# A change to a kernel

A Trainium2 kernel in raw Bass. Each change is traced through the code before it is run; then its result is given, and at the end why.

## The inputs

The reference program's inputs, by name, type and shape:

~~~text
x: float32 [4, 2048, 512]
ctx_1024: float32 [4, 154, 512]
g_xattn: float32 [1]
g_ffn: float32 [1]
L0_xattn_Wq: float32 [512, 512]
L0_xattn_Wk: float32 [512, 512]
L0_xattn_Wv: float32 [512, 512]
L0_xattn_Wo: float32 [512, 512]
L0_ffn_W_r: float32 [512, 512]
L0_ffn_W_k: float32 [512, 512]
L0_ffn_W_v: float32 [512, 512]
L0_ffn_mu_r: float32 [512]
L0_ffn_mu_k: float32 [512]
~~~

## The kernel

This version passes the check below. Parts that the changes do not touch are left out, as marked.

~~~python
from contextlib import ExitStack
import concourse.bass as bass
from concourse import mybir
F32 = mybir.dt.float32
F32R = mybir.dt.float32r
F16 = mybir.dt.float16
ALU = mybir.AluOpType
ACT = mybir.ActivationFunctionType
AX = mybir.AxisListType
HI, LO = 0, 1
PRODUCTS = ((HI, HI), (HI, LO), (LO, HI))
def flamingo_block(nc, x, ctx_columns, g_xattn, g_ffn, Wq, Wk, Wv, Wo, W_r, W_k, W_v, mu_r, mu_k, out):
    B, T, D = x.shape
    H = 16
    DH = D // H
    P = 128
    C = D // P
    G = H // 4
    N = 512
    TT = N // P
    BLOCKS = B * T // N
    PER_BATCH = T // N
    S = 154
# ... lines 24 to 26 left out
    EPS = 1e-5
# ... lines 28 to 34 left out
    xt_scratch = nc.dram_tensor("xt_scratch", [2, P, N // TAIL, 2 * TAIL], F32, kind="Internal").ap()
    vt_scratch = nc.dram_tensor("vt_scratch", [B, TAIL, 2, D], F16, kind="Internal").ap()
    with ExitStack() as ctx:
        def sb(name, shape, dt):
            return ctx.enter_context(nc.sbuf_tensor(name, shape, dt))
        def psum(name):
            return ctx.enter_context(nc.psum_tensor(name, [P, 512], F32))
        def sem(name):
            return ctx.enter_context(nc.semaphore(name))
        def as_loaded(name):
            with nc.sbuf_tensor(f"{name}_loaded", [P, 2, C, N], F32) as whole:
                return whole[:, LO, :, :]
        def parts(name):
            return as_loaded(name), sb(name, [P, 2, C, N], F32R)
        (WqT_loaded, WqT), (WoT_loaded, WoT), (WrT_loaded, WrT), (WkT2_loaded, WkT2), (WvT2_loaded, WvT2) = (
            parts(n) for n in ("WqT", "WoT", "WrT", "WkT2", "WvT2"))
# ... lines 51 to 53 left out
        with nc.sbuf_tensor("x2_before", [P, C * N], F32), nc.sbuf_tensor("x2", [P, C, N + 1], F32) as x2:
            pass
        buf2 = sb("buf2", [P, 2, C, N], F32R)
        sb("x2_end", [P, 2 * C], F32)
        buf3_loaded, buf3 = parts("buf3")
        buf4 = sb("buf4", [P, 2, C, N], F32R)
        k_all = sb("k_all", [P, G, S], F32R)
        k_low = sb("k_low", [P, G, P], F32R)
        k_tail = sb("k_tail", [P, 2, G, 4, TAIL], F32R)
        v_main = sb("v_main", [P, 2, D], F16)
        v_tail = sb("v_tail", [P, 2, G, 4, TAIL], F16)
        ones_main = sb("ones_main", [P, DH], F16)
        ones_tail = sb("ones_tail", [P, 4, DH], F16)
        xa = sb("xa", [P, TT, D], F32)
        x1 = sb("x1", [P, TT, D], F32)
        pq = sb("pq", [P, 5, 2, N], F16)
        place = sb("place", [P, 8, N], F32)
        mm = sb("mm", [P, TT, P], F32)
        mT = sb("mT", [P, N], F32R)
        tail_rows = sb("tail_rows", [P, B], F32)
        ident = sb("ident", [P, P], F32)
        negsel = sb("negsel", [P, G, P], F32R)
        mask = sb("mask", [P, 1], F32)
        minus_half = sb("minus_half", [P, 1], F32)
        flag = sb("flag", [P, BLOCKS], F32)
        carry = sb("carry", [P, C], F32)
        mu = sb("mu", [P, 2, C], F32)
# ... lines 81 to 86 stand in the diff
        nm = sb("nm", [P, 2, TT], F32)
        nb = sb("nb", [P, 2, TT], F32)
        eps = sb("eps", [P, 1], F32)
        recip = sb("recip", [P, N // 32], F32)
        k2 = (place[:, 0, :], place[:, 1, :])
# ... lines 92 to 94 left out
        diff = place[:, 4:8, :]
# ... lines 96 to 102 left out
        k2_end = [place[:, c % 2, N // 2 * (c // 2):N // 2 * (c // 2 + 1)] for c in range(C)]
        th_end = [buf3_loaded[:, t, :] for t in range(TT)]
        s_bank = [psum(f"s_bank{n}") for n in range(4)]
        o_bank, d_bank = psum("o_bank"), psum("d_bank")
        g_bank = [psum(f"g_bank{n}") for n in range(2)]
# ... lines 108 to 128 left out
        x1_loaded = [sem(f"x1_loaded{t}") for t in range(TT)]
        out_stored = [sem(f"out_stored{t}") for t in range(TT)]
        bn_ready, mean_ready, var_eps_ready, rstd_ready, norm_ready = (
            [sem(f"{n}{which}") for which in (1, 2)]
            for n in ("bn_ready", "mean_ready", "var_eps_ready", "rstd_ready", "norm_ready"))
# ... lines 134 to 142 left out
        reduced = sem("reduced")
# ... lines 144 to 147 left out
        d_turned, recip_ready, recip_spread, attn32_ready = (
            sem(n) for n in ("d_turned", "recip_ready", "recip_spread", "attn32_ready"))
        attn_hi, attn_lo = sem("attn_hi"), sem("attn_lo")
        wo_done, x1_ready = sem("wo_done"), sem("x1_ready")
        x2_done, x2_ready = sem("x2_done"), sem("x2_ready")
# ... lines 153 to 158 stand in the diff
        xk_lo, xr_lo = sem("xk_lo"), sem("xr_lo")
        k_done, k2_ready, k2_hi, k2_lo = (sem(n) for n in ("k_done", "k2_ready", "k2_hi", "k2_lo"))
        relu_ready = [sem("relu01_ready"), sem("relu23_ready")]
        out_last = sem("out_last")
        r_done, th_ready, v_done, u_ready, out_ready = (sem(n) for n in ("r_done", "th_ready", "v_done", "u_ready", "out_ready"))
        SCORE_UNITS = G * 5
        score_bank = [s_bank[n % 4] for _ in range(G) for n in range(5)]
        ROUNDS = [[(g, t) for t in range(3)] for g in range(3)] + [[(g, 3) for g in range(3)], [(3, t) for t in range(3)], [(3, 3)]]
        MAX_UNITS = 4 * len(ROUNDS)
        LAST = BLOCKS - 1
        xT_bank = [d_bank, s_bank[1], s_bank[2], s_bank[3]]
# ... lines 170 to 173 left out
        K_BANK = R_BANK = V_BANK = WO_BANK = [g_bank[n] for n in (0, 1, 0, 1)]
        HALF = N // 2
        K_END = s_bank[0:2] + s_bank[3:4] + g_bank[0:1]
        R_END = [g_bank[1], d_bank, g_bank[1], d_bank]
        V_END = [s_bank[2], o_bank, s_bank[0], s_bank[1]]
# ... lines 179 to 184 stand in the diff
        late = ((Wo, WoT, WoT_loaded), (W_k, WkT2, WkT2_loaded), (W_v, WvT2, WvT2_loaded), (W_r, WrT, WrT_loaded))
        weights = early + late
        gate_of = {len(early): gate[:, 2:3], len(early) + 2: gate[:, 3:4]}
        EARLY_UNITS, ALL_UNITS = C * len(early), C * len(weights)
        def units(n):
            return range(C * n, C * n + C)
        ctx_loaded_at, ctx_parts = (buf3_loaded, xnT_loaded), (buf3, xnT)
        TILES, FIRST_TILE = (2, 3), (0, 2)
# ... lines 193 to 196 left out
        kv_bank = s_bank[0:3] + s_bank[0:1] + [o_bank, d_bank] + [g_bank[n % 2] for n in range(7)]
        k_stage = place[:, 0:3, :].rearrange("p a n -> p (a n)").bitcast(F32R).rearrange("p (h s n) -> p h s n", h=2, s=2)
        first_keys = x1[:, :, :].bitcast(F32R).rearrange("p a n -> p (a n)").rearrange("p (s g n) -> p s g n", s=2, g=G)
# ... lines 200 to 213 left out
        def half(h):
            return slice(HALF * h, HALF * h + HALF)
        def halves(h):
            return LAST * C + C * h
# ... lines 218 to 223 left out
        def _(sp):
            def load_weight(u, signal):
                sp.dma_start(w_loaded(u), weights[u // C][0][P * (u % C):P * (u % C) + P, :]).then_inc(signal, 16)
            def load_ctx(item):
                first, last = P * FIRST_TILE[item], P * (FIRST_TILE[item] + TILES[item])
                sp.dma_start(ctx_loaded_at[item][:, :, 0:last - first],
                             ctx_columns[:, first:last].rearrange("(c p) n -> p c n", p=P)).then_inc(ctx_loaded[item], 16)
# ... lines 231 to 274 left out
            def load_x1(i, t):
                sp.dma_start(x1[:, t, :], x_tiles[i, t]).then_inc(x1_loaded[t], 16)
# ... lines 277 to 292 left out
            def store_out(i, t):
                sp.wait_ge(out_ready, i * TT + t + 1)
                sp.dma_start(out_tiles[i, t], x1[:, t, :] if t < TT - 1 else kept).then_inc(out_stored[t], 16)
            def keep_x1(i):
                later(sp, out_stored[TT - 1], 16 * i)
                sp.wait_ge(xn2_last, i + 1)
                sp.dma_start(kept, x1[:, TT - 1, :]).then_inc(x1_kept, 16)
# ... lines 300 to 369 left out
            with sp.Fori(1, BLOCKS - 1) as i:
                step(i, True, True)
            step(BLOCKS - 1, True, False)
            for t in range(TT - 1):
                store_out(BLOCKS - 1, t)
            sp.wait_ge(out_last, 1)
            sp.dma_start(out_tiles[BLOCKS - 1, TT - 1], kept).then_inc(out_stored[TT - 1], 16)
            for t in range(TT):
                sp.wait_ge(out_stored[t], 16 * BLOCKS)
        @block.gpsimd
        def _(pool):
# ... lines 381 to 406 left out
            link(nc.gpsimd.memset(eps[:, :], EPS))
            pool.wait_ge(ident_ready, 1)
            link(nc.gpsimd.memset(flag[:, 0:BLOCKS:PER_BATCH], 0.0))
            link(nc.gpsimd.memset(carry[:, :], 0.0))
            link(nc.gpsimd.memset(mm[:, :, :], 0.0))
            link(nc.gpsimd.memset(k_tail[:].bitcast(F32), 0.0))
            nc.gpsimd.memset(v_tail[:, :, :, :, :], 0.0).then_inc(consts_ready, 1)
# ... lines 414 to 422 stand in the diff
                pool.wait_ge(rstd_ready[which], n)
                nc.gpsimd.tensor_tensor(nb[:, which, t:t + 1], nm[:, which, t:t + 1], rstd[:, which, t:t + 1], ALU.mult).then_inc(norm_ready[which], 1)
            def first_column(i):
                later(pool, r_done, i * TT)
                later(pool, carry_ready, i)
                nc.gpsimd.tensor_tensor(x2[:, :, 0], carry[:, :], flag[:, bass.ds(i, 1)].to_broadcast([P, C]), ALU.mult).then_inc(x2_first, 1)
            def difference(i, t):
                pool.wait_ge(x2_ready, i * TT + t + 1)
# ... lines 431 to 433 left out
                tokens, before = slice(1 + P * t, 1 + P * t + P), slice(P * t, P * t + P)
                nc.gpsimd.tensor_tensor(diff[:, :, before], x2[:, :, tokens], x2[:, :, before], ALU.subtract).then_inc(diff_ready, 1)
            def xT_low_half(i, h, part):
                chunks, n = slice(2 * part, 2 * part + 2), i * TT + 2 * h + part + 1
# ... lines 438 to 443 stand in the diff
            def k2_square(i, c):
                wait_relu(pool, i, c)
                nc.gpsimd.tensor_tensor(k2[c % 2], k2[c % 2], k2[c % 2], ALU.mult).then_inc(k2_ready, 1)
            def k2_low(i, c):
                pool.wait_ge(k2_hi, i * C + c + 1)
                nc.gpsimd.tensor_tensor(buf1[:, LO, c, :], k2[c % 2], buf1[:, HI, c, :].bitcast(F32), ALU.subtract).then_inc(k2_lo, 1)
            def attn_low(i, g):
                pool.wait_ge(attn_hi, i * G + g + 1)
                nc.gpsimd.tensor_tensor(buf3[:, LO, g, :], attn32, buf3[:, HI, g, :].bitcast(F32), ALU.subtract).then_inc(attn_lo, 1)
            def output(i, t):
# ... lines 454 to 456 left out
                rows = x1[:, t, :] if t < TT - 1 else kept
                nc.gpsimd.tensor_tensor(rows, th[t % 2], rows, ALU.add).then_inc(out_ready, 1)
# ... lines 459 to 462 left out
            def ctx_low_later():
                for m in range(TILES[1]):
                    parts, tokens = ctx_parts[1], slice(P * m, P * m + P)
                    pool.wait_ge(ctx_hi, FIRST_TILE[1] + m + 1)
                    nc.gpsimd.tensor_tensor(parts[:, LO, :, tokens], ctx_loaded_at[1][:, :, tokens], parts[:, HI, :, tokens].bitcast(F32),
                                            ALU.subtract).then_inc(ctx_lo_pool, 1)
            def weight_low(some):
                for u in some:
                    pool.wait_ge(w_hi, u + 1)
                    nc.gpsimd.tensor_tensor(w_part(u, LO), w_loaded(u), w_part(u, HI).bitcast(F32), ALU.subtract).then_inc(w_lo_pool, 1)
# ... lines 473 to 479 left out
            for j in range(4):
                rows = slice(DH * j, DH * j + DH)
# ... lines 482 to 495 left out
            def step(i, ffn, pre):
# ... lines 497 to 521 left out
                    return
                norm(1, i, 0)
                norm(1, i, 1)
                difference(i, 0)
                norm(1, i, 2)
# ... lines 527 to 532 stand in the diff
                    output(i - 1, TT - 1)
            step(0, False, True)
            with pool.Fori(1, BLOCKS - 1) as i:
                step(i, True, True)
            step(BLOCKS - 1, True, False)
            output(LAST - 1, TT - 1)
            norm(1, LAST, 0)
            norm(1, LAST, 1)
            difference(LAST, 0)
            norm(1, LAST, 2)
            difference(LAST, 2)
            norm(1, LAST, 3)
            difference(LAST, 3)
            for h in range(2):
                for c in range(C):
                    n = halves(h) + c + 1
                    pool.wait_ge(relu_ready[0], 2 * LAST + C * h + c + 1)
                    nc.gpsimd.tensor_tensor(k2_end[c], k2_end[c], k2_end[c], ALU.mult).then_inc(k2_ready, 1)
                    pool.wait_ge(k2_hi, n)
                    nc.gpsimd.tensor_tensor(buf1[:, LO, c, half(h)], k2_end[c], buf1[:, HI, c, half(h)].bitcast(F32),
                                            ALU.subtract).then_inc(k2_lo, 1)
            for t in range(TT - 1):
                pool.wait_ge(u_ready, LAST * TT + t + 2)
                nc.gpsimd.tensor_tensor(x1[:, t, :], th_end[t], x1[:, t, :], ALU.add).then_inc(out_ready, 1)
        @block.scalar
        def _(act):
# ... lines 559 to 571 left out
            def ctx_high(item):
                act.wait_ge(ctx_loaded[item], 16)
                for m in range(TILES[item]):
                    tokens = slice(P * m, P * m + P)
# ... lines 576 to 606 left out
            def xT_high_half(i, h, part):
                act.wait_ge(xT_loaded[h], (i - 1) * 64)
                chunks = slice(2 * part, 2 * part + 2)
# ... lines 610 to 622 left out
            def q_high(i, g, loop):
                act.wait_ge(q_done, i * G + g + 1)
                if loop:
                    act.wait_ge(scores_done, i * SCORE_UNITS)
                high(buf4[:, HI, g, :], Q_BANK[g][:, :], q_hi)
            def q_copy(i, g, turned):
                if g < 2 and not turned:
                    act.wait_ge(xT_done, i * TT + g + 3)
                elif g >= 2:
                    act.wait_ge(q_lo, i * G + g - 1)
                nc.scalar.activation(q32[g], Q_BANK[g][:, :], ACT.Copy).then_inc(q_copied, 1)
            def q_split(i, g, loop, turned=False):
                q_high(i, g, loop)
                q_copy(i, g, turned)
# ... lines 637 to 661 left out
            def x2_copy(i, t):
# ... lines 663 to 665 left out
                if t < TT - 1:
                    nc.scalar.activation(dst, src, ACT.Copy).then_inc(x2_ready, 1)
                else:
                    nc.scalar.activation(dst[:, 0:2, :], src[:, 0:2, :], ACT.Copy).then_inc(x2_half, 1)
                    nc.scalar.activation(dst[:, 2:4, :], src[:, 2:4, :], ACT.Copy).then_inc(x2_ready, 1)
# ... lines 671 to 675 left out
            def xk_high(i, c):
                mix_high(i, buf3, c, xk_bank, xk_mixed, xk_hi)
# ... lines 678 to 703 left out
            def step(i, ffn, pre):
# ... lines 705 to 762 left out
                for g in range(G - 1):
                    q_split(i + 1, g, True, ffn)
                if not ffn:
                    for n in range(7):
                        act.wait_ge(later_stored[n], LATER_STORES[n])
                for t in range(TT):
# ... lines 769 to 777 stand in the diff
                step(i, True, True)
            step(BLOCKS - 1, True, False)
            def end_high(dst, h, c, mixed_ready, hi_ready):
                act.wait_ge(mixed_ready, halves(h) + c + 1)
                high(dst[:, HI, c, half(h)], MIX_END[c % 2][:, half(h)], hi_ready)
            def end_k_high(h, c):
                end_high(xk_end, h, c, xk_mixed, xk_hi)
            def end_r_high(h, c):
                end_high(xr_end, h, c, xr_mixed, xr_hi)
            def end_relu(h, c):
# ... lines 788 to 790 left out
                nc.scalar.activation(k2_end[c], K_END[c][:, half(h)], ACT.Relu).then_inc(relu_ready[0], 1)
            def end_k2_high(h, c):
                act.wait_ge(k2_ready, halves(h) + c + 1)
                high(buf1[:, HI, c, half(h)], k2_end[c], k2_hi)
            def end_tanh(t):
                act.wait_ge(r_done, LAST * TT + t + 1)
                nc.scalar.activation(th_end[t], R_END[t][:, :], ACT.Tanh, scale=0.5).then_inc(th_ready, 1)
            def end_x2_copy(t):
                act.wait_ge(x2_done, LAST * TT + t + 1)
                later(act, r_done, LAST * TT)
                nc.scalar.activation(x2[:, :, 1 + P * t:1 + P * t + P],
                                     X2_END[t][:, :].rearrange("p (c n) -> p c n", c=C), ACT.Copy).then_inc(x2_ready, 1)
            norm2(LAST, 0, True)
            norm2(LAST, 1, True)
# ... lines 805 to 807 left out
            norm2(LAST, 2, True)
# ... lines 809 to 831 left out
        def _(dve):
            def low(dst, src, hi, done):
                nc.vector.tensor_tensor(dst, src, hi.bitcast(F32), ALU.subtract).then_inc(done, 1)
            dve.wait_ge(heads_ready, 1)
            nc.vector.tensor_copy(negsel[:, :, :].rearrange("p g n -> p (g n)"), place[:, 6, :]).then_inc(dve_small, 1)
            def weight_low(units):
                for u in units:
                    dve.wait_ge(w_hi, u + 1)
                    if u // C in gate_of:
                        nc.vector.scalar_tensor_tensor(w_part(u, LO), w_loaded(u), gate_of[u // C], w_part(u, HI).bitcast(F32),
                                                       ALU.mult, ALU.subtract).then_inc(w_lo, 1)
# ... lines 843 to 849 left out
            def kv_low_part(u):
                dve.wait_ge(kv_hi, u + 1)
                if KV[u] == (0, "v", 0):
                    nc.vector.scalar_tensor_tensor(kv_place(u, LO), kv_product(u), mask[:, :], kv_place(u, HI),
                                                   ALU.mult, ALU.subtract).then_inc(kv_lo, 1)
                elif KV[u][1] == "v":
                    nc.vector.tensor_tensor(kv_place(u, LO), kv_product(u), kv_place(u, HI), ALU.subtract).then_inc(kv_lo, 1)
                else:
                    low(kv_place(u, LO), kv_product(u), kv_place(u, HI), kv_lo)
            def moments(which, i, t, src):
                nc.vector.bn_stats(stats[:, which, t, :], src).then_inc(bn_ready[which], 1)
                dve.wait_ge(bn_ready[which], i * TT + t + 1)
                nc.vector.tensor_scalar(nm[:, which, t:t + 1], stats[:, which, t, 1:2], stats[:, which, t, 4:5], -0.5,
                                        ALU.add, ALU.mult).then_inc(mean_ready[which], 1)
                nc.vector.bn_aggr(mv[:, which, t, :], stats[:, which, t, :]).then_inc(mean_ready[which], 1)
# ... lines 865 to 885 left out
            def xT_low(i, t):
                dve.wait_ge(xT_hi, i * TT + t + 1)
                cols = slice(P * t, P * t + P)
                src = xT_bank[t][:, :].rearrange("p (c n) -> p c n", c=C)
                nc.vector.tensor_tensor(xnT[:, LO, :, cols], src, xnT[:, HI, :, cols].bitcast(F32), ALU.subtract).then_inc(xT_lo, 1)
# ... lines 891 to 894 left out
            def xT_low_part(i):
                dve.wait_ge(xT_hi, i * TT + 3)
                nc.vector.tensor_tensor(xnT_part[LO][:, 0:2, :, 1, :], xnT_loaded_part[:, 0:2, :, 1, :],
                                        xnT_part[HI][:, 0:2, :, 1, :].bitcast(F32), ALU.subtract).then_inc(xT_lo, 1)
            def reduce_max(i, r, heads=range(4)):
                (g, t), pairs = ROUNDS[r][0], len(ROUNDS[r])
                for j in heads:
                    if r == j == 0:
                        later(dve, mT_done, i)
                    dve.wait_ge(max_done, i * MAX_UNITS + 4 * r + j + 1)
                    scores = s_bank[j][:, 0:S * pairs].rearrange("p (n s) -> p n s", n=pairs)
                    column = TAIL * j + g
                    maxima = mm[:, t:t + pairs, column] if ROUNDS[r][-1][1] > t else mm[:, t, column:column + pairs]
                    nc.vector.reduce_max(maxima, scores, AX.X).then_inc(reduced, 1)
            def p_low(i, g, n):
                dve.wait_ge(p_full, i * SCORE_UNITS + 5 * g + n + 1)
                nc.vector.tensor_tensor(pq[:, n, LO, :], score_bank[5 * g + n][:, :], pq[:, n, HI, :], ALU.subtract).then_inc(p_lo, 1)
            def attend(i, g):
# ... lines 913 to 922 left out
                nc.vector.transpose(attn32, recip[:, :, None].to_broadcast([P, N // 32, 32])).then_inc(recip_spread, 1)
                dve.wait_ge(recip_spread, n)
                nc.vector.tensor_tensor(attn32, o_bank[:, :], attn32, ALU.mult).then_inc(attn32_ready, 1)
# ... lines 926 to 929 left out
            def gated(i, t, bank):
                dve.wait_ge(th_ready, i * TT + t + 1)
                dve.wait_ge(v_done, i * TT + t + 1)
                nc.vector.scalar_tensor_tensor(th[t % 2], th[t % 2], 1.0, bank[:, :], ALU.add, ALU.mult).then_inc(u_ready, 1)
            def residual(i, t, whole=True):
                dve.wait_ge(x1_loaded[t], 16 * (i + 1))
                dve.wait_ge(wo_done, i * TT + t + 1)
                nc.vector.tensor_tensor(x1[:, t, :], WO_BANK[t][:, :], x1[:, t, :], ALU.add).then_inc(x1_ready, 1)
                if whole:
                    moments2(i, t)
# ... lines 940 to 965 stand in the diff
                    dve.wait_ge(xk_lo, i * C + c - 1)
                nc.vector.scalar_tensor_tensor(xk_bank[c][:, :], diff[:, c, :], mu[:, 1, c:c + 1], x2[:, c, 0:N], ALU.mult, ALU.add).then_inc(xk_mixed, 1)
            def mix_r(i, c, queries=True):
                if c == 0:
                    dve.wait_ge(xk_lo, (i + 1) * C)
                elif c != 2:
                    dve.wait_ge(xr_lo, i * C + (c + 1) // 2)
                elif queries:
                    dve.wait_ge(mT_ready, i + 2)
                nc.vector.scalar_tensor_tensor(xr_bank[c][:, :], diff[:, c, :], mu[:, 0, c:c + 1], x2[:, c, 0:N], ALU.mult, ALU.add).then_inc(xr_mixed, 1)
# ... lines 976 to 980 left out
            def xk_low(i, c):
                mix_low(i, buf3, c, xk_bank, xk_hi, xk_lo)
# ... lines 983 to 986 left out
            nc.vector.tensor_scalar(gate[:, 2:3], gate_tanh[:, 0:1], 1.0, None, ALU.mult).then_inc(dve_small, 1)
            nc.vector.tensor_scalar(gate[:, 3:4], gate_tanh[:, 1:2], 0.5, None, ALU.mult).then_inc(dve_small, 1)
# ... lines 989 to 994 left out
            def step(i, ffn, pre):
# ... lines 996 to 1055 left out
                elif pre:
# ... lines 1057 to 1065 left out
                if not ffn:
                    weight_low(units(5)[2:])
                reduce_max(i + 1, 2)
                residual(i, 0)
                reduce_max(i + 1, 3, (0, 1))
# ... lines 1071 to 1081 stand in the diff
                    gated(i - 1, TT - 1, V_BANK[TT - 1])
                xk_low(i, 1)
                mix_k(i, 2)
                mix_k(i, 3)
                xk_low(i, 2)
# ... lines 1087 to 1089 left out
            with dve.Fori(1, BLOCKS - 1) as i:
                step(i, True, True)
            step(BLOCKS - 1, True, False)
            def end_difference(part):
                dve.wait_ge(x2_ready, LAST * TT + 2)
                chunks = slice(2 * part, 2 * part + 2)
                nc.vector.tensor_tensor(diff[:, chunks, P:2 * P], x2[:, chunks, P + 1:2 * P + 1], x2[:, chunks, P:2 * P],
                                        ALU.subtract).then_inc(diff_last[part], 1)
            def end_mix(h, c, m, column, mixed_ready):
                dve.wait_ge(diff_ready, LAST * (TT - 1) + (1, 3)[h])
                dve.wait_ge(diff_last[c // 2], LAST + 1)
                if c >= 2:
                    dve.wait_ge((xr_lo, xk_lo)[column], halves(h) + c - 1)
                elif m > 1:
                    dve.wait_ge((xk_lo, xr_lo)[column], halves(h if column == 0 else h - 1) + c + 3)
                nc.vector.scalar_tensor_tensor(MIX_END[c % 2][:, half(h)], diff[:, c, half(h)], mu[:, column, c:c + 1],
                                               x2[:, c, half(h)], ALU.mult, ALU.add).then_inc(mixed_ready, 1)
            def end_k_mix(h, c):
                end_mix(h, c, 8 * h + c, 1, xk_mixed)
            def end_r_mix(h, c):
                end_mix(h, c, 8 * h + 4 + c, 0, xr_mixed)
            def end_low(dst, h, c, hi_ready, lo_ready):
                dve.wait_ge(hi_ready, halves(h) + c + 1)
                low(dst[:, LO, c, half(h)], MIX_END[c % 2][:, half(h)], dst[:, HI, c, half(h)], lo_ready)
# ... lines 1114 to 1117 left out
            def end_gated(t):
                dve.wait_ge(th_ready, LAST * TT + t + 1)
                dve.wait_ge(v_done, LAST * TT + t + 1)
                nc.vector.scalar_tensor_tensor(th_end[t], th_end[t], 1.0, V_END[t][:, :], ALU.add, ALU.mult).then_inc(u_ready, 1)
            gated(LAST - 1, TT - 1, V3_END)
            for t in range(3):
                residual(LAST, t)
# ... lines 1125 to 1127 left out
            end_k_mix(0, 1)
            end_k_low(0, 0)
            residual(LAST, 3, False)
            end_k_low(0, 1)
            end_k_mix(0, 2)
# ... lines 1133 to 1139 stand in the diff
            norm2_last(LAST)
            end_r_low(0, 1)
            end_r_mix(0, 2)
            end_r_mix(0, 3)
            end_r_low(0, 2)
# ... lines 1145 to 1153 left out
            dve.wait_ge(x1_kept, 16 * BLOCKS)
            dve.wait_ge(u_ready, BLOCKS * TT + 1)
            nc.vector.tensor_tensor(kept, th_end[TT - 1], kept, ALU.add).then_inc(out_last, 1)
        @block.tensor
        def _(pe):
            def product(dst, stationary, moving, chunks, before=None):
                for c in range(chunks):
                    if before:
                        before(c)
                    for n, (s, m) in enumerate(PRODUCTS):
                        ins = nc.tensor.matmul(dst, stationary(s, c), moving(m, c), start=(c, n) == (0, 0),
                                               stop=(c, n) == (chunks - 1, len(PRODUCTS) - 1))
                return ins
# ... lines 1167 to 1170 left out
            def cols(n):
                return slice(P * n, P * n + P)
            def rows(j):
                return slice(DH * j, DH * j + DH)
            def keys_or_values(u, before=None):
                item, kind, n = KV[u]
                if u == 0:
                    pe.wait_ge(ctx_lo, TILES[0])
                elif u == 3:
                    pe.wait_ge(kv_lo, 1)
                elif u == G:
                    pe.wait_ge(w_lo_pool, C)
                elif u == FIRST_LATER:
                    pe.wait_ge(ctx_lo_pool, TILES[1])
                    pe.wait_ge(q_copied, G)
                elif u > FIRST_LATER + 1:
                    pe.wait_ge(kv_lo, u - 1)
                if kind == "k":
                    product(kv_product(u), lambda s, c: buf1[:, s, c, cols(n)], lambda m, c: ctx_parts[item][:, m, c, 0:P * TILES[item]], C,
                            (lambda c: pe.wait_ge(w_lo, c + 1)) if u == 0 else None).then_inc(kv_done, 1)
                else:
                    product(kv_product(u), lambda s, c: ctx_parts[item][:, s, c, cols(n)], lambda m, c: buf2[:, m, c, :], C,
                            before).then_inc(kv_done, 1)
            for u in range(G):
                keys_or_values(u)
            def xT(i, t):
                pe.wait_ge(xn1_ready, i * TT + t + 1)
                if i and t == 0:
                    pe.wait_ge(attn32_ready, G - 1)
# ... lines 1200 to 1206 stand in the diff
                        pe.wait_ge(first_tails, FIRST_TAILS)
# ... lines 1208 to 1213 stand in the diff
                        ins = nc.tensor.matmul(s_bank[j][:, S * n:S * n + S], buf4[rows(j), HI, g, cols(t)], k_all[rows(j), g, :],
                                               start=True, stop=True)
                        if n == len(ROUNDS[r]) - 1:
                            ins.then_inc(max_done, 1)
            def query(i, g, loop, before=None):
                if not loop:
                    later(pe, q_copied, g - 1)
                product(Q_BANK[g][:, :], lambda s, c: WqT[:, s, c, cols(g)], lambda m, c: xnT[:, m, c, :], C,
                        before).then_inc(q_done, 1)
            def tokens_of(block, h):
                return block.rearrange("p (a h n) -> p a h n", a=4, h=2)[:, :, h, :]
            def query_half(i, g, h):
                for n, (s, m) in enumerate(((HI, HI), (LO, HI), (HI, LO))):
# ... lines 1227 to 1230 left out
                    elif m == LO and h:
                        maxima(i + 1, 0)
                    for c in range(C):
                        ins = nc.tensor.matmul(tokens_of(Q_BANK[g][:, :], h), WqT[:, s, c, cols(g)], tokens_of(xnT[:, m, c, :], h), start=(n, c) == (0, 0),
# ... lines 1235 to 1237 left out
            def maxima_transposed(i):
                pe.wait_ge(reduced, (i + 1) * MAX_UNITS)
                later(pe, x2_ready, i * TT - 1)
                transposed(mT_bank, [mm[:, t, :] for t in range(TT)]).then_inc(mT_done, 1)
            def head_scores(i, g):
# ... lines 1243 to 1245 left out
                for k, (s, q) in enumerate(PRODUCTS):
                    for j in range(4):
                        keys = k_all[rows(j), g, 0:P] if s == HI else k_low[rows(j), g, :]
                        nc.tensor.matmul(s_bank[j][:, :], keys, buf4[rows(j), q, g, :], start=k == 0, stop=False)
                if g == 0:
                    pe.wait_ge(mT_ready, i + 1)
                for j in range(4):
                    nc.tensor.matmul(s_bank[j][:, :], negsel[rows(j), g, DH * j:DH * j + 1].to_broadcast([DH, P]), mT[rows(j), :],
                                     start=False, stop=True).then_inc(scores_done, 1)
            def tail_scores(i, g):
                pe.wait_ge(p_lo, i * SCORE_UNITS + 5 * g + 1)
                for k, (s, q) in enumerate(PRODUCTS):
                    nc.tensor.matmul(s_bank[0][:, :], k_tail[:, s, g, :, :].rearrange("p j s -> p (j s)"), buf4[:, q, g, :],
                                     start=k == 0, stop=False)
                nc.tensor.matmul(s_bank[0][:, :], negsel[:, g, :], mT[:, :], start=False, stop=True).then_inc(scores_done, 1)
            def values(i, g, by_pe):
                pe.wait_ge(p_lo, i * SCORE_UNITS + 5 * g + 5)
                later(pe, attn32_ready, i * G + g)
                if g == 0:
                    pe.wait_ge(v_loaded, 16 * V_LOADS * (i + 1))
                    later(pe, x2_ready, i * TT)
                elif g == G - 1 and by_pe:
# ... lines 1268 to 1281 left out
            def project(i, t, pre, before=None):
                def whole(c):
                    if before:
                        before(c)
                    if t == 0:
                        pe.wait_ge(attn_lo, i * G + c + 1)
                if t >= 2:
                    pe.wait_ge(x1_ready, i * TT + t - 1)
                elif pre:
                    pe.wait_ge(q_copied, (i + 1) * G + t + 2)
                elif t == 0:
# ... lines 1293 to 1299 stand in the diff
                else:
                    pe.wait_ge(xn2_last, i + 1)
                if t < 2:
                    pe.wait_ge(attn32_ready, (i + 1) * G)
                else:
                    pe.wait_ge(x2_ready, i * TT + t - 1)
                transposed(x2_bank[t], [xn2[t % 2][:, cols(c)] for c in range(C)]).then_inc(x2_done, 1)
            def ffn_k(i, columns, before=None):
# ... lines 1308 to 1311 left out
                for e in range(C):
                    if before:
                        before(e)
                    pe.wait_ge(xk_lo, i * C + e + 1)
                    for c in columns:
                        if e == 0 and c == 1:
                            pe.wait_ge(u_ready, i * TT + 1)
                        for n, (s, m) in enumerate(PRODUCTS):
                            ins = nc.tensor.matmul(K_BANK[c][:, :], WkT2[:, s, e, cols(c)], buf3[:, m, e, :],
# ... lines 1321 to 1323 left out
            def ffn_r(i, t):
# ... lines 1325 to 1328 left out
                product(R_BANK[t][:, :], lambda s, c: buf2[:, s, c, cols(t)], lambda m, c: WrT[:, m, c, :], C,
                        (lambda c: pe.wait_ge(xr_lo, i * C + c + 1)) if t == 0 else None).then_inc(r_done, 1)
            def ffn_v(i, t, beside=None):
                if t == TT - 1:
                    pe.wait_ge(x1_ready, (i + 2) * TT)
# ... lines 1334 to 1336 left out
            def v_product(i, t, bank, before=None):
                if t == 0:
                    pe.wait_ge(k2_lo, (i + 1) * C)
                product(bank[:, :], lambda s, c: buf1[:, s, c, cols(t)], lambda m, c: WvT2[:, m, c, :], C, before).then_inc(v_done, 1)
            def at(chunk, what):
                return lambda c: what() if c == chunk else None
# ... lines 1343 to 1348 left out
            for n, (s, m) in enumerate(((HI, HI), (LO, HI), (HI, LO))):
                if m == LO:
                    pe.wait_ge(xT_lo, TT)
                for c in range(C):
                    ins = nc.tensor.matmul(Q_BANK[0][:, :], WqT[:, s, c, cols(0)], xnT[:, m, c, :], start=(n, c) == (0, 0),
                                           stop=(n, c) == (len(PRODUCTS) - 1, C - 1))
            ins.then_inc(q_done, 1)
            query(0, 1, False, at(1, lambda: maxima(0, 0)))
# ... lines 1357 to 1363 stand in the diff
                    maxima(i, 5)
                    ffn_k(i - 1, (2,), before=at(2, lambda: maxima_transposed(i)))
                else:
                    keys_or_values(G + 1, at(3, lambda: maxima(i, 5)))
                    maxima_transposed(i)
# ... lines 1369 to 1371 left out
                else:
                    keys_or_values(FIRST_LATER)
# ... lines 1374 to 1376 left out
                else:
                    keys_or_values(FIRST_LATER + 1)
                values(i, 0, not ffn)
# ... lines 1380 to 1382 left out
                else:
                    keys_or_values(FIRST_LATER + 2)
# ... lines 1385 to 1387 left out
                else:
                    keys_or_values(FIRST_LATER + 3)
                values(i, 1, not ffn)
# ... lines 1391 to 1393 left out
                else:
                    keys_or_values(FIRST_LATER + 4)
# ... lines 1396 to 1398 left out
                else:
                    keys_or_values(FIRST_LATER + 5)
                values(i, 2, not ffn)
# ... lines 1402 to 1404 left out
                else:
                    keys_or_values(KV_UNITS - 1)
# ... lines 1407 to 1414 left out
                values(i, 3, not ffn)
# ... lines 1416 to 1426 left out
                elif pre:
                    pe.wait_ge(xT_lo, 2 * TT)
                    query(1, 0, True)
                    query(1, 1, True, at(2, lambda: maxima(1, 0)))
                if pre:
                    pe.wait_ge(q_copied, (i + 1) * G + 1)
                    query(i + 1, 2, True, at(3, lambda: maxima(i + 1, 1)))
                    project(i, 0, pre, at(3, lambda: maxima(i + 1, 2)))
# ... lines 1435 to 1444 stand in the diff
                    else:
                        pe.wait_ge(w_lo, 4 * C)
                    maxima(i + 1, 4)
            step(0, False, True)
            with pe.Fori(1, BLOCKS - 1) as i:
                step(i, True, True)
            step(BLOCKS - 1, True, False)
            def end_x2_transposed(t):
                if t < TT - 1:
                    pe.wait_ge(xn2_ready, LAST * (TT - 1) + t + 1)
                else:
                    pe.wait_ge(xn2_last, LAST + 1)
                if t < 2:
                    pe.wait_ge(attn32_ready, BLOCKS * G)
                else:
                    pe.wait_ge(x2_ready, LAST * TT + t)
                transposed(X2_END[t], [xn2[t % 2][:, cols(c)] for c in range(C)]).then_inc(x2_done, 1)
            def end_k(h, before):
                if h == 0:
                    pe.wait_ge(x1_ready, LAST * TT + 3)
                else:
                    pe.wait_ge(relu_ready[0], 2 * LAST + C)
                for e in range(C):
                    before(e)
                    pe.wait_ge(xk_lo, halves(h) + e + 1)
                    for c in range(C):
                        for n, (s, m) in enumerate(PRODUCTS):
                            ins = nc.tensor.matmul(K_END[c][:, half(h)], WkT2[:, s, e, cols(c)], xk_end[:, m, e, half(h)],
# ... lines 1473 to 1475 left out
            def end_r(t):
                if t == 0:
                    pe.wait_ge(x1_ready, BLOCKS * TT)
                elif t == 1:
                    pe.wait_ge(x2_ready, BLOCKS * TT)
                else:
                    pe.wait_ge(th_ready, LAST * TT + t - 1)
                product(R_END[t][:, :], lambda s, c: xr_end[:, s, c, cols(t)], lambda m, c: WrT[:, m, c, :], C,
                        lambda c: pe.wait_ge(xr_lo, halves(t // 2) + c + 1)).then_inc(r_done, 1)
            def end_v(t):
                if t < 2:
                    pe.wait_ge(xr_lo, halves(1) + C)
                else:
                    pe.wait_ge(relu_ready[0], 2 * LAST + C + t - 1)
                product(V_END[t][:, :], lambda s, c: buf1[:, s, c, cols(t)], lambda m, c: WvT2[:, m, c, :], C,
                        lambda c: pe.wait_ge(k2_lo, halves(t // 2) + c + 1)).then_inc(v_done, 1)
            product(V3_END[:, :], lambda s, c: buf1[:, s, c, cols(TT - 1)], lambda m, c: WvT2[:, m, c, :], C).then_inc(v_done, 1)
# ... lines 1493 to 1525 left out
~~~

## The check

Each version is built for the chip and then run in the instruction-level simulator with its race detector on. The run must end, and the outputs must be finite and agree with the reference within bounds. A version can fail by a data race, a semaphore race, a deadlock, NaN or inf, wrong values, a read of memory that it has not written, or a refusal by the build. The simulator fills memory that was never written with NaN and refuses most reads of bytes that still belong to an earlier tile. The race detector takes semaphore waits and drains, with what follows from them, as order. Queue order serves between TensorE's matmuls and transposes, except in the row-tile case below; on another engine it does not order a compute instruction's write after an earlier compute instruction's read, whatever the distance. It also counts as data races, when nothing orders them, two engines on one PSUM bank and 32-partition quadrant, reads included; two matmuls from different row tiles of one tiling mode into one bank and quadrant; and two Pool instructions in which different Q7 cores both read or both write the same 16 partitions, the cores being counted from each operand's start partition. A wait on an engine's compute instruction covers its earlier compute instructions. Most reads of SBUF or PSUM bytes last written under another tensor's name are refused, padding included.

## Change 1, to the kernel above

~~~diff
--- before.py
+++ after.py
@@ -81,6 +81,7 @@
         gate = sb("gate", [P, 4], F32)
         gate_tanh = sb("gate_tanh", [P, 2], F32)
         stats = sb("stats", [P, 2, TT, 6], F32)
+        stats_last = sb("stats_last", [P, 2, 6], F32)
         mv = sb("mv", [P, 2, TT, 2], F32)
         ve = sb("ve", [P, 2, TT], F32)
         rstd = sb("rstd", [P, 2, TT], F32)
@@ -153,6 +154,8 @@
         x2_first, carry_ready = sem("x2_first"), sem("carry_ready")
         diff_ready = sem("diff_ready")
         xn2_last, x2_half = sem("xn2_last"), sem("x2_half")
+        wo_half, x1_half, bn_half, mean_last, aggregated, var_last = (
+            sem(n) for n in ("wo_half", "x1_half", "bn_half", "mean_last", "aggregated", "var_last"))
         diff_last = [sem("diff_last01"), sem("diff_last23")]
         xk_mixed, xk_hi = sem("xk_mixed"), sem("xk_hi")
         xr_mixed, xr_hi = sem("xr_mixed"), sem("xr_hi")
@@ -179,6 +182,7 @@
         V3_END = s_bank[2]
         MIX_END = [s_bank[2], o_bank]
         X2_END = [o_bank, d_bank, d_bank, d_bank]
+        WO_LAST = [s_bank[0], g_bank[1]]
         Q_BANK = [g_bank[n] for n in (1, 0, 1, 0)]
         K_LOADS, V_LOADS, FIRST_TAILS = 7, 5, 5
         early = ((Wk, buf1, buf1_loaded), (Wq, WqT, WqT_loaded), (Wv, buf2, buf2_loaded))
@@ -414,9 +418,13 @@
             def norm(which, i, t):
                 n = i * TT + t + 1
                 last = which == 1 and t == TT - 1
-                pool.wait_ge(mean_ready[which], 2 * n)
-                nc.gpsimd.tensor_tensor(ve[:, which, t:t + 1], mv[:, which, t, 1:2], eps[:, :], ALU.add).then_inc(var_eps_ready[which], 1)
-                pool.wait_ge(var_eps_ready[which], n)
+                summed = n if which == 0 else i * (TT - 1) + t + 1
+                if last:
+                    pool.wait_ge(var_last, i + 1)
+                else:
+                    pool.wait_ge(mean_ready[which], 2 * summed)
+                    nc.gpsimd.tensor_tensor(ve[:, which, t:t + 1], mv[:, which, t, 1:2], eps[:, :], ALU.add).then_inc(var_eps_ready[which], 1)
+                    pool.wait_ge(var_eps_ready[which], summed)
                 nc.gpsimd.tensor_tensor(rstd[:, which, t:t + 1], ve[:, which, t:t + 1], minus_half[:, :], ALU.pow).then_inc(rstd_ready[which], 1)
                 if last:
                     return
@@ -438,6 +446,11 @@
                 pool.wait_ge(xT_hi, n)
                 nc.gpsimd.tensor_tensor(xnT_part[LO][:, chunks, :, h, :], xnT_loaded_part[:, chunks, :, h, :],
                                         xnT_part[HI][:, chunks, :, h, :].bitcast(F32), ALU.subtract).then_inc(xT_lo_pool, 1)
+            def difference_last(i):
+                pool.wait_ge(x2_ready, (i + 1) * TT)
+                pool.wait_ge(xk_mixed, i * C + 2)
+                nc.gpsimd.tensor_tensor(diff[:, 2:4, N - P:N], x2[:, 2:4, N - P + 1:N + 1], x2[:, 2:4, N - P:N],
+                                        ALU.subtract).then_inc(diff_last[1], 1)
             def q_low(i, g):
                 pool.wait_ge(q_copied, i * G + g + 1)
                 nc.gpsimd.tensor_tensor(buf4[:, LO, g, :], q32[g], buf4[:, HI, g, :].bitcast(F32), ALU.subtract).then_inc(q_lo, 1)
@@ -527,6 +540,7 @@
                 difference(i, 1)
                 norm(1, i, 3)
                 difference(i, 2)
+                difference_last(i)
                 pool.wait_ge(xk_mixed, (i + 1) * C)
                 q_low(i + 1, 3)
                 if ffn:
@@ -769,9 +783,10 @@
                     if t < TT - 1:
                         norm2(i, t, ffn)
                     x2_copy(i, t)
-                if pre:
-                    q_split(i + 1, 3, True, ffn)
-                for c in range(C):
+                q_high(i + 1, 3, True)
+                xk_high(i, 0)
+                q_copy(i + 1, 3, ffn)
+                for c in range(1, C):
                     xk_high(i, c)
             step(0, False, True)
             with act.Fori(1, BLOCKS - 1) as i:
@@ -940,26 +955,48 @@
             def moments2(i, t):
                 dve.wait_ge(x1_ready, i * TT + t + 1)
                 moments(1, i, t, x1[:, t, :])
+            def aggregate_last(i, values, first, second):
+                nc.vector.tensor_scalar(nm[:, 1, TT - 1:TT], first, second, -0.5, ALU.add, ALU.mult).then_inc(mean_last, 1)
+                nc.vector.bn_aggr(mv[:, 1, TT - 1, :], values).then_inc(aggregated, 1)
+                dve.wait_ge(aggregated, i + 1)
+                nc.vector.tensor_scalar(ve[:, 1, TT - 1:TT], mv[:, 1, TT - 1, 1:2], EPS, None, ALU.add).then_inc(var_last, 1)
+            def residual_last(i):
+                t = TT - 1
+                dve.wait_ge(x1_loaded[t], 16 * (i + 1))
+                for h in range(2):
+                    if h == 0:
+                        dve.wait_ge(wo_half, i + 1)
+                    else:
+                        dve.wait_ge(wo_done, i * TT + t + 1)
+                    nc.vector.tensor_tensor(x1[:, t, half(h)], WO_LAST[h][:, half(h)], x1[:, t, half(h)],
+                                            ALU.add).then_inc((x1_half, x1_ready)[h], 1)
+                    if h == 0:
+                        dve.wait_ge(x1_half, i + 1)
+                    else:
+                        dve.wait_ge(x1_ready, i * TT + t + 1)
+                    nc.vector.bn_stats(stats_last[:, h, :], x1[:, t, half(h)]).then_inc((bn_half, bn_ready[1])[h], 1)
+                dve.wait_ge(bn_half, i + 1)
+                dve.wait_ge(bn_ready[1], i * TT + t + 1)
+                aggregate_last(i, stats_last[:, :, :], stats_last[:, 0, 1:2], stats_last[:, 1, 1:2])
             def norm2_last(i):
                 t = TT - 1
                 dve.wait_ge(rstd_ready[1], i * TT + t + 1)
                 dve.wait_ge(x2_done, i * TT + t - 1)
                 nc.vector.tensor_scalar(xn2[t % 2], x1[:, t, :], mv[:, 1, t, 0:1], rstd[:, 1, t:t + 1],
                                         ALU.subtract, ALU.mult).then_inc(xn2_last, 1)
-            def difference_last(i, half):
-                if half == 0:
-                    dve.wait_ge(diff_ready, (i + 1) * (TT - 1))
-                    dve.wait_ge(x2_half, i + 1)
-                else:
-                    dve.wait_ge(x2_ready, (i + 1) * TT)
-                chunks = slice(2 * half, 2 * half + 2)
-                nc.vector.tensor_tensor(diff[:, chunks, N - P:N], x2[:, chunks, N - P + 1:N + 1], x2[:, chunks, N - P:N],
-                                        ALU.subtract).then_inc(diff_last[half], 1)
+            def difference_last(i):
+                dve.wait_ge(x2_half, i + 1)
+                nc.vector.tensor_tensor(diff[:, 0:2, N - P:N], x2[:, 0:2, N - P + 1:N + 1], x2[:, 0:2, N - P:N],
+                                        ALU.subtract).then_inc(diff_last[0], 1)
             def keep_carry(i):
                 dve.wait_ge(x2_ready, (i + 1) * TT)
                 dve.wait_ge(x2_first, i + 1)
                 nc.vector.tensor_copy(carry[:, :], x2[:, :, N]).then_inc(carry_ready, 1)
             def mix_k(i, c):
+                if c == 0:
+                    dve.wait_ge(diff_ready, (i + 1) * (TT - 1))
+                elif c == 1:
+                    dve.wait_ge(x2_ready, (i + 1) * TT)
                 if c % 2 == 0:
                     dve.wait_ge(diff_last[c // 2], i + 1)
                 if c >= 2:
@@ -1071,11 +1108,10 @@
                 residual(i, 1)
                 reduce_max(i + 1, 3, (2, 3))
                 residual(i, 2)
-                residual(i, 3)
+                residual_last(i)
                 norm2_last(i)
-                difference_last(i, 0)
+                difference_last(i)
                 mix_k(i, 0)
-                difference_last(i, 1)
                 mix_k(i, 1)
                 xk_low(i, 0)
                 if ffn:
@@ -1133,7 +1169,10 @@
             end_k_mix(0, 3)
             end_k_low(0, 2)
             end_k_low(0, 3)
-            moments2(LAST, 3)
+            dve.wait_ge(x1_ready, BLOCKS * TT)
+            nc.vector.bn_stats(stats[:, 1, TT - 1, :], x1[:, TT - 1, :]).then_inc(bn_ready[1], 1)
+            dve.wait_ge(bn_ready[1], BLOCKS * TT)
+            aggregate_last(LAST, stats[:, 1, TT - 1, :], stats[:, 1, TT - 1, 1:2], stats[:, 1, TT - 1, 4:5])
             end_r_mix(0, 0)
             end_r_mix(0, 1)
             end_r_low(0, 0)
@@ -1200,7 +1239,7 @@
                 elif i:
                     pe.wait_ge(p_lo, SCORE_UNITS - 4 + t)
                 transposed(xT_bank[t], [xa[:, t, cols(c)] for c in range(C)]).then_inc(xT_done, 1)
-            def maxima(i, r):
+            def maxima(i, r, first=False):
                 if r == 0:
                     pe.wait_ge(k_loaded, 16 * K_LOADS * (i + 1) - 16 * FIRST_TAILS)
                     if isinstance(i, int) and i == 0:
@@ -1208,6 +1247,8 @@
                     later(pe, p_lo, i * SCORE_UNITS)
                 else:
                     pe.wait_ge(reduced, i * MAX_UNITS + 4 * r)
+                if not first and r == 4:
+                    pe.wait_ge(x1_half, i)
                 pe.wait_ge(q_hi, i * G + ROUNDS[r][-1][0] + 1)
                 for n, (g, t) in enumerate(ROUNDS[r]):
                     for j in range(4):
@@ -1293,7 +1334,13 @@
                     pe.wait_ge(u_ready, i * TT)
                 else:
                     pe.wait_ge(th_ready, i * TT)
-                product(WO_BANK[t][:, :], lambda s, c: buf3[:, s, c, cols(t)], lambda m, c: WoT[:, m, c, :], C, whole).then_inc(wo_done, 1)
+                if t < TT - 1 or not pre:
+                    product(WO_BANK[t][:, :], lambda s, c: buf3[:, s, c, cols(t)], lambda m, c: WoT[:, m, c, :], C, whole).then_inc(wo_done, 1)
+                else:
+                    pe.wait_ge(reduced, (i + 1) * MAX_UNITS + 13)
+                    for h in range(2):
+                        product(WO_LAST[h][:, half(h)], lambda s, c: buf3[:, s, c, cols(t)], lambda m, c: WoT[:, m, c, half(h)],
+                                C, before if h else None).then_inc((wo_half, wo_done)[h], 1)
             def x2_transposed(i, t):
                 if t < TT - 1:
                     pe.wait_ge(xn2_ready, i * (TT - 1) + t + 1)
@@ -1357,7 +1404,7 @@
             query(0, 2, False, at(1, lambda: maxima(0, 1)))
             query(0, 3, False, at(1, lambda: maxima(0, 2)))
             maxima(0, 3)
-            keys_or_values(G, at(3, lambda: maxima(0, 4)))
+            keys_or_values(G, at(3, lambda: maxima(0, 4, True)))
             def step(i, ffn, pre):
                 if ffn:
                     ffn_k(i - 1, (0, 1))
@@ -1435,10 +1482,9 @@
                     project(i, 1, pre)
                     project(i, 2, pre, at(0, lambda: maxima(i + 1, 3)))
                     x2_transposed(i, 0)
-                    project(i, 3, pre)
-                    x2_transposed(i, 1)
+                    project(i, 3, pre, at(2, lambda: x2_transposed(i, 1)))
                     pe.wait_ge(x1_ready, i * TT + 3)
-                    query(i + 1, 3, True, at(3, lambda: x2_transposed(i, 2)))
+                    query(i + 1, 3, True, at(2, lambda: x2_transposed(i, 2)))
                     x2_transposed(i, 3)
                     if ffn:
                         ffn_v(i - 1, 3)
~~~

### Trace

1. Hunks in diff order.
- `stats_last` [P,2,6] F32 is added, 48 bytes per partition.
- Six semaphores are added: `wo_half, x1_half, bn_half, mean_last, aggregated, var_last`.
- `WO_LAST = [s_bank[0], g_bank[1]]`.
- Pool `norm`: for which=1, t=3 the variance+eps comes from DVE through `var_last`; the `mean_ready` and `var_eps_ready` thresholds use `summed`.
- Pool gains `difference_last` (chunks 2:4, `diff_last[1]`), called after `difference(i, 2)`.
- ACT: `q_high(i+1,3)`, `xk_high(i,0)`, `q_copy(i+1,3)`, then `xk_high` 1..3.
- DVE: `aggregate_last`, `residual_last`, a shorter `difference_last`, and new waits in `mix_k`. The step body and end moments follow them.
- PE: `maxima` round 4 waits `x1_half`; `project` t=3 is split into two column halves; the first call is exempt; two transposes move.

2. Does half 0 overwrite unread scores in s_bank[0]? `ROUNDS` has 3+1+1+1 = 6 entries, so MAX_UNITS = 24. Round 3 head 0 is reduction 4*3+1 = 13. PE waits `reduced >= (i+1)*24 + 13`, exactly the DVE read of s_bank[0] for round 3 of block i+1. Round 3 was issued in `project(i, 2, pre, at(0, ...))`, earlier on PE. DVE reduces heads 0,1 between residuals 0 and 1, with no need of project 3. It closes without a cycle.

3. Does round 4 overwrite half 0 before DVE reads it? `maxima(i+1,4)` waits `x1_half >= i+1`. DVE gives one increment per block, so block 0 gives 1 and round 4 of block 1 waits for 1; a middle block i=2 needs 3 and has 3. `maxima(0, 4, True)` has no earlier block and skips it. Between the row-tile writes of head 0 and the full-array product stand the reduction and then `x1_half`, so neither pair rests on queue order. Heads 1..3 use other banks.

4. g_bank[1] for half 1: `x1_ready >= i*TT+2` proves residual 1 has read it. `query(i+1,3)` uses g_bank[0] after `x1_ready` i*TT+3. `ffn_v(i-1,3)` waits (i+1)*TT, incremented only by the second half. It holds.

5. Can `x2_transposed(i,1)` inside the second product damage the accumulation? The Trainium skill's PSUM page says `first_mm` clears bits in its own bank and written quadrants only. The list `x2_bank` is left out, but its waits point at the attention banks: tiles 0,1 wait `attn32_ready` and tile 2 waits tile 0's copy. Nothing printed places it in g_bank[1]. The transpose needs norm2 of tile 1, which needs residual 1 and `x2_copy(0)`, both supplied by earlier PE work. In `query(i+1,3)` the tile-2 transpose moves from chunk 3 to chunk 2; it needs residual 2 and the copies of tiles 0 and 1. No cycle arises.

6. Counts. `wo_done` stays 4 per block, the half-1 product giving the fourth. `x1_ready` and `bn_ready[1]` also stay at 4. `mean_ready[1]` falls from 8 to 6 per block; Pool waits 2*(3i+t+1): block 0 asks 2,4,6 and block 1 asks 8,10,12. `var_eps_ready[1]` receives 3 per block and `summed` asks 3i+t+1. `rstd_ready[1]` remains 4 per block. `var_last` at LAST comes from the end call. All agree.

7. Statistics operands. `bn_stats` of half 0 follows a wait on `x1_half`, and half 1 one on `x1_ready`. Both are waited on through `bn_half` and `bn_ready[1]` before aggregation. Each half is 256 columns and gives six values, so `stats_last` is fully written under its own name. `nm` of tile 3 gets a mean of two even-element means, which is not the full mean, but `norm` returns before reading it and `norm2_last` uses `mv`. The `mv` read follows `aggregated`. The eps add takes immediate `EPS`.

8. Reuse of small buffers. `stats_last` is rewritten next block after DVE has waited on `aggregated`, covering both readers. `ve` of tile 3 is rewritten after DVE waited on `rstd_ready[1]`. Pool rewrites `rstd` only after a `var_last` increment issued after the previous `norm2_last`. All ordered.

9. DVE `difference_last` dropped `diff_ready`. It reads chunks 0:2, columns 384..512. Column 384 comes from the tile-2 copy and the rest from the half copy; `x2_half` covers both on ACT. It reads none of Pool's `diff`. `mix_k(i,0)` then waits `diff_ready >= 3(i+1)` before reading the whole row, and `diff_last[0]`. `mix_k(i,1)` waits the full `x2_ready`, restoring what the deleted second difference supplied before the second bank is written.

10. Pool `difference_last` waits `x2_ready` and `xk_mixed >= i*C+2`. `mix_k(0)` needs the already issued `difference(i,2)` and DVE's own `diff_last[0]`, `mix_k(1)` needs `x2_ready`, and `mix_k(2)` waits `diff_last[1]`. No cycle. The `xk_mixed` wait also covers last block's DVE reads of `diff`. At the end DVE increments `diff_last[1]`, but each `mix_k(i,2)` has already observed Pool's earlier increment, so the two producers are ordered.

11. ACT reorder. Could `xk_high(i,0)` before `q_copy(i+1,3)` lock? Its mix does not depend on the `q_copied` value that `q_copy(i+1,3)` gives. `q_copy` waits `q_lo >= (i+1)*4+2`, the low half of group 1, and the only `q_low` after Pool's `xk_mixed` wait is group 3. `xk_high(i,1)` follows `q_copy`, and DVE's second low needs it. No cycle.

12. The same reorder and g_bank[0]: `q_copy(i+1,3)` reads Q_BANK[3] = g_bank[0], and the next `ffn_k(i,(0,1))` writes K_BANK[0] = g_bank[0]. The printed wait `xk_lo >= i*C+1` formerly implied the copy, as ACT did it before `xk_high(0)`. Now it does not, and round 4 waits `q_hi`, not `q_copied`. Whether PE waits on `q_copied` depends on the four opening lines of `ffn_k`, which are left out. K column 1 waits `u_ready`, which comes too late for column 0. This place stays open.

13. The end path. `project(LAST,3,False)` keeps WO_BANK and `wo_done`. `residual(LAST,3,False)` makes `x1_ready` BLOCKS*TT, then one `bn_stats` over 512 columns makes `bn_ready[1]` BLOCKS*TT. `norm(1,LAST,3)` gets its `var_last`. No reader there waits for `wo_half` or `x1_half`.

14. Ranking: no certain fault appears in the printed lines. The riskiest new access is the half product into s_bank[0], closed by `reduced ... + 13` on one side and `x1_half` on the other. The remaining doubt is g_bank[0] in step 12, which would be a data race if the left-out waits do not cover the copy. The forecast is a pass.

Verdict before the run: it passes the check (chance of passing: 66 in 100).

### Result

The version passed the check. It also gave the right result on a Trainium2 chip.

## Why change 1 passed

A near version failed with a data race:

~~~text
PsumBankConflict: PSUM bank conflict (core 0): DVE WRITE(d_bank) and the earlier Activation READ(d_bank) both use PSUM bank 5, partitions 0-31, and nothing orders them: the earlier instruction is Activation instruction #130 and engine DVE is only synchronized with Activation instructions through #129.
Prior Instruction I-1148 : ACT Activation out=[dt.float32@x2_set+1411:[[2052, 128], [513, 2], [1, 128]]] in=[dt.float32@d_bank_set+256:[[512, 128], [1, 256]], 0, 1, 0] func=ActivationFunctionType.Copy  update:S[x2_ready]++1
[cut]
~~~

From that version to this one:

~~~diff
--- before.py
+++ after.py
@@ -996,4 +996,6 @@
                 if c == 0:
                     dve.wait_ge(diff_ready, (i + 1) * (TT - 1))
+                elif c == 1:
+                    dve.wait_ge(x2_ready, (i + 1) * TT)
                 if c % 2 == 0:
                     dve.wait_ge(diff_last[c // 2], i + 1)
~~~

The easiest place to break was the bank written by `mix_k(i, 1)`. ACT copies the last x2 tile out of PSUM in two halves. The first increments `x2_half`, the second increments `x2_ready`. The new `difference_last` on DVE waits only for `x2_half`. The deleted second difference had waited for `x2_ready` before `mix_k(i, 1)` and so protected the bank as well as its own data. That difference now runs on Pool, and DVE first waits for it, through `diff_last[1]`, at c == 2.

The line that keeps order is the branch `elif c == 1:` with `dve.wait_ge(x2_ready, (i + 1) * TT)`.

The near version differs by exactly these lines. Its message names a DVE write to `d_bank` and an Activation read at `d_bank_set+256`, 256 columns, updating `x2_ready`: the second half copy. DVE was synchronized through #129, likely the half that increments `x2_half`, but not #130. The message does not name the writing instruction; it is likely `mix_k(i, 1)`, since the `xk_bank` list is left out.

The rule that decides is in the check and on the PSUM skill page: two engines on one bank and quadrant need an order, even at different addresses. The version passed the simulator and gave the right result on the chip; the near version's chip behaviour is not run.

The trace in hindsight. The forecast was right. Step 9 decided it: `mix_k(i,1)` "waits the full `x2_ready`" in place of the deleted difference, before the second bank is written. It did not name `d_bank`, and step 14 ranked the half product into `s_bank[0]` as riskier. Step 12's doubt about `g_bank[0]` rested on the left-out opening of `ffn_k`; the pass shows no race there, without showing which line orders it. Step 5 rested on the left-out `x2_bank` list, step 11 partly on left-out Pool lines, and step 7 on an assumed layout of `bn_stats`.

To carry over. When an operation moves to another engine, list what its old waits also protected on the engine it leaves, in particular a PSUM bank that a later instruction there overwrites while a split copy's second half is still being read.
